# A change to a kernel

A Trainium2 kernel in raw Bass. Each change is traced through the code before it is run; then its result is given, and at the end why.

## The inputs

From the reference program:

~~~python
kernel_name = 'mk_sandwich_d4_jaxref_r8_0198a7'
~~~

The reference program's inputs, by name, type and shape:

~~~text
L0_attn_x: float32 [8, 256, 128]
L0_attn_w_q: float32 [128, 1024]
L0_attn_w_k: float32 [128, 1024]
L0_attn_w_v: float32 [128, 2048]
L0_attn_w_a: float32 [128, 16]
L0_attn_w_b: float32 [128, 16]
L0_attn_w_g: float32 [128, 2048]
L0_attn_w_out: float32 [2048, 128]
L0_attn_A_log: float32 [16]
L0_attn_dt_bias: float32 [16]
L0_attn_conv_q: float32 [1024, 4]
L0_attn_conv_k: float32 [1024, 4]
L0_attn_conv_v: float32 [2048, 4]
L0_attn_norm_w: float32 [128]
L0_ffn_wqkv: float32 [2, 128, 1536]
L0_ffn_q_scale: float32 [2, 64]
L0_ffn_k_scale: float32 [2, 64]
L0_ffn_wo: float32 [2, 512, 128]
L0_ffn_ln_g: float32 [2, 128]
L0_ffn_ln_b: float32 [2, 128]
L0_ffn_w1: float32 [2, 128, 682]
L0_ffn_b1: float32 [2, 682]
L0_ffn_w2: float32 [2, 341, 128]
L0_ffn_b2: float32 [2, 128]
L1_attn_W1_q: float32 [64, 256]
L1_attn_W2_q: float32 [64, 256]
L1_attn_W1_k: float32 [64, 128]
L1_attn_W2_k: float32 [64, 128]
L1_attn_Wv: float32 [128, 128]
L1_attn_bv: float32 [128]
L1_attn_Wo: float32 [128, 128]
L1_attn_bo: float32 [128]
L1_ffn_w1_w: float32 [512, 128]
L1_ffn_w1_s: float32 [512]
L1_ffn_w2_w: float32 [512, 128]
L1_ffn_w2_s: float32 [512]
L1_ffn_h1_w: float32 [512, 512]
L1_ffn_h1_s: float32 [512]
L1_ffn_h2_w: float32 [512, 512]
L1_ffn_h2_s: float32 [512]
L1_ffn_w3_w: float32 [128, 512]
L1_ffn_w3_s: float32 [128]
L2_attn_Wq: float32 [128, 1024]
L2_attn_Wk: float32 [128, 1024]
L2_attn_Wv: float32 [128, 1024]
L2_attn_Wo: float32 [1024, 128]
L2_ffn_gate_W: float32 [128, 8]
L2_ffn_gate_b: float32 [8]
L2_ffn_expert_W: float32 [8, 128, 128]
L2_ffn_expert_b: float32 [8, 128]
L3_attn_ln1_w: float32 [128]
L3_attn_ln1_b: float32 [128]
L3_attn_ln2_w: float32 [128]
L3_attn_ln2_b: float32 [128]
L3_attn_m1_W_in: float32 [512, 128]
L3_attn_m1_conv_w: float32 [256, 4]
L3_attn_m1_conv_b: float32 [256]
L3_attn_m1_W_xp: float32 [136, 256]
L3_attn_m1_W_dt: float32 [256, 8]
L3_attn_m1_dt_b: float32 [256]
L3_attn_m1_A_log: float32 [256, 64]
L3_attn_m1_D: float32 [256]
L3_attn_m1_W_out: float32 [128, 256]
L3_attn_m2_W_in: float32 [512, 128]
L3_attn_m2_conv_w: float32 [256, 4]
L3_attn_m2_conv_b: float32 [256]
L3_attn_m2_W_xp: float32 [136, 256]
L3_attn_m2_W_dt: float32 [256, 8]
L3_attn_m2_dt_b: float32 [256]
L3_attn_m2_A_log: float32 [256, 64]
L3_attn_m2_D: float32 [256]
L3_attn_m2_W_out: float32 [128, 256]
L3_ffn_w_gate: int32 [384, 128]
L3_ffn_w_up: int32 [384, 128]
L3_ffn_w_down: int32 [128, 384]
~~~

## The kernel

This version passes the check below. Parts that the changes do not touch are left out, as marked.

~~~python
from contextlib import ExitStack
import concourse.bass as bass
from concourse import mybir
F32 = mybir.dt.float32
BF16 = mybir.dt.bfloat16
I32 = mybir.dt.int32
ALU = mybir.AluOpType
ACT = mybir.ActivationFunctionType
AXX = mybir.AxisListType.X
P = 128
B, T, D = 8, 256, 128
NT = B * T // P
TPB = T // P
# ... lines 14 to 18 left out
        sb = lambda name, shape, dt=F32: ctx.enter_context(nc.sbuf_tensor(name, shape, dt))
        self.banks = ctx.enter_context(nc.psum_tensor("banks", [P, 8, 512], F32))
        self.bank = [self.banks[:, i, :] for i in range(8)]
        self.X = sb("residual", [P, NT, D])
        self.Y = sb("block_out", [P, NT, D])
        self.HT = sb("norm_featmajor", [P, B, PAD + T])
        self.H = sb("norm", [P, NT, D])
        self.ident = sb("ident", [P, P])
# ... lines 27 to 33 left out
    def sb(self, name, shape, dt=F32):
        return self.ctx.enter_context(self.nc.sbuf_tensor(f"{name}_{self.id}", shape, dt))
# ... lines 36 to 48 left out
def across(ap, n):
    return ap.unsqueeze(1).to_broadcast([ap.shape[0], n, *ap.shape[1:]])
# ... lines 51 to 72 left out
def layer_norm_steps(nc, dve, src, stats, mv, rstd, var_ready, rstd_ready, r, apply):
    HALF = NT // 2
    for half in range(2):
# ... lines 76 to 82 left out
        cols = slice(half * HALF, (half + 1) * HALF)
# ... lines 84 to 88 left out
def normalise(k, add_y=False, make_ht=True, src=None, affine=None, norm=True, meanwhile=None):
# ... lines 90 to 92 left out
    with Part(k) as p:
# ... lines 94 to 97 left out
        H = k.H
# ... lines 99 to 102 left out
        with nc.Block() as block:
# ... lines 104 to 108 left out
            def _(pool):
                nc.gpsimd.memset(half[:], -0.5)
                pool.drain()
                for n in range(2 * rounds):
                    cols = slice(n % 2 * NT // 2, (n % 2 + 1) * NT // 2)
# ... lines 114 to 179 left out
        normalise(k, add_y, meanwhile=weights)
# ... lines 181 to 249 left out
        normalise(k, add_y, meanwhile=weights)
# ... lines 251 to 289 left out
def lay_out_experts(i, d, np):
    E = 8
# ... lines 292 to 297 left out
def ffn_experts(k, add_y):
# ... lines 299 to 301 left out
    with Part(k) as p:
# ... lines 303 to 305 left out
        S, M, W, V = (p.sb(n, [P, NT, E]) for n in ("score", "mask", "weight", "tmp"))
# ... lines 307 to 309 left out
        AT = p.sb("weighted_act", [P, 2, E, D])
# ... lines 311 to 330 left out
        normalise(k, add_y, meanwhile=weights)
# ... lines 332 to 489 left out
def flash_attn(k, add_y):
# ... lines 491 to 493 left out
    HG = 4
    NP = H // HG
    with Part(k) as p:
# ... lines 497 to 502 left out
        S = p.sb("probs", [P, 2, 2, HG, T])
        SW = p.sb("weighted", [P, 2, HG, T])
        PT = p.sb("weighted_keymajor", [P, 2, HG * TPB, P])
        OT = p.sb("heads_out_featmajor", [P, 2, CB, T])
# ... lines 507 to 541 left out
        normalise(k, add_y, meanwhile=weights)
        with nc.Block() as block:
            @block.tensor
            def _(pe):
                pe.wait_ge(loaded, 96)
                def project(b, slot, n, i, o):
                    if i == 0:
                        pe.wait_ge(xb_ready, b + 1)
                    if n < 8:
                        for h in range(2):
                            c = n % 4 * 2 + h
                            mm = nc.tensor.matmul(o[:, h * T:(h + 1) * T], w["qk"[n // 4]][:, c * P:(c + 1) * P], xb[:, slot],
                                                  start=True, stop=True)
                    else:
                        t, h = (n - 8) // 2, (n - 8) % 2
                        mm = nc.tensor.matmul(o, xb[:, slot, t * P:(t + 1) * P], w["v"][:, h * 512:(h + 1) * 512],
# ... lines 558 to 563 left out
                def score(b, slot, j, u):
# ... lines 565 to 568 left out
                    for h in range(HG):
                        c, r = (j * HG + h) // 2, h % 2 * DK
                        mm = nc.tensor.matmul(k.bank[2 * u + h % 2][:, h // 2 * T:(h // 2 + 1) * T],
# ... lines 572 to 574 left out
                def turn(b, slot, j, u):
# ... lines 576 to 579 left out
                    for h in range(HG):
                        for kt in range(TPB):
                            at = h * TPB + kt
                            mm = nc.tensor.transpose(k.bank[4 + at // 4][:, at % 4 * P:(at % 4 + 1) * P],
                                                     SW[:, u, h, kt * P:(kt + 1) * P], k.ident[:])
                    mm.then_inc(turned, 1)
                def last_projection(slot, parts):
                    for n in parts:
                        t, c = n // CB, n % CB
                        mm = nc.tensor.matmul(k.bank[6][:, 256 + t * D:256 + (t + 1) * D], OT[:, slot, c, t * P:(t + 1) * P],
                                              wo[:, c, :], start=c == 0, stop=c == CB - 1)
                    return mm
                def values(b, slot, j, u):
# ... lines 593 to 596 left out
                    for h in range(HG):
                        hd = j * HG + h
                        at = h % 2 * 2 + h // 2
                        for kt in range(TPB):
                            mm = nc.tensor.matmul(k.bank[6][h % 2 * DK:(h % 2 + 1) * DK, h // 2 * P:(h // 2 + 1) * P],
                                                  v2[:, slot, kt, hd * DK:(hd + 1) * DK], PT[:, u, at * TPB + kt, :],
                                                  start=kt == 0, stop=kt == TPB - 1)
                    if u == 1 and j % 2 == 0 and not (isinstance(b, int) and b == 0):
                        mm = last_projection(1 - slot, range(4 * j, 4 * j + 8))
# ... lines 606 to 659 left out
                def out(b, slot, j, u):
                    act.wait_ge(heads, (b * NP + j) * 2 + u + 1)
                    if j == 2 and u == 1 and not (isinstance(b, int) and b == 0):
                        out_block(b - 1)
                    nc.scalar.activation(OT[:, slot, 2 * j:2 * j + 2, u * P:(u + 1) * P],
                                         k.bank[6][:, 0:2 * P].rearrange("p (c t) -> p c t", t=P), ACT.Copy).then_inc(heads_out, 1)
# ... lines 666 to 773 left out
def plucker_attn(k, add_y):
# ... lines 775 to 779 left out
    with Part(k) as p:
# ... lines 781 to 785 left out
        HALF, STEP = H // 2, P + DH
# ... lines 787 to 794 left out
        E = p.sb("probs", [P, 2, 4, T + P])
        rsum = p.sb("rsum", [P // 2, 2, T])
        OT = p.sb("heads_out_featmajor", [P, T])
# ... lines 798 to 801 left out
        ot_ready, final, done = (p.sem(n) for n in ("ot_ready", "final", "done"))
# ... lines 803 to 810 left out
        normalise(k, add_y, meanwhile=weights)
        with nc.Block() as block:
            @block.tensor
            def _(pe):
                pe.wait_ge(loaded, 80)
                def out_of(pe, b, g):
# ... lines 817 to 822 left out
                    for r in range(4):
                        h = 4 * g + r
                        first, last = h % HALF == 0, h % HALF == HALF - 1
# ... lines 826 to 909 left out
            def _(dve):
# ... lines 911 to 946 left out
                def spread(b):
                    if not (isinstance(b, int) and b == 0):
                        dve.wait_ge(heads, b * G)
                    for t in range(TPB):
                        for a in range(2):
                            cols = slice(a * P // 2, (a + 1) * P // 2)
# ... lines 953 to 1068 left out
def window_attention_layer(k, l, add_y):
    nc, H, DK, HALF = k.nc, 8, 64, 32
    CB, HG, NU, W0, W1 = H * DK // P, 4, 2, P, 192
    with Part(k) as p:
# ... lines 1073 to 1082 left out
        S = p.sb("scores", [P, 2, HG, W0 + W1])
        E = p.sb("probs", [P, 2, HG, W0 + T])
# ... lines 1085 to 1088 left out
        OT = p.sb("heads_out_featmajor", [P, CB, T])
# ... lines 1090 to 1119 left out
        with nc.Block() as block:
            @block.tensor
            def _(pe):
# ... lines 1123 to 1181 left out
                def turn_out(b, u):
                    pe.wait_ge(q["heads_out"], b * NU + u + 1)
                    for n in range(2 * TPB):
                        c, t = 2 * u + n // TPB, n % TPB
                        i = nc.tensor.transpose(k.bank[7][:, n * P:(n + 1) * P], O[:, t, c * P:(c + 1) * P], k.ident[:])
                    i.then_inc(q["o_turned"], 1)
# ... lines 1188 to 1218 left out
            def _(act):
                def move_v(b):
                    act.wait_ge(q["read_out"], b * TPB + TPB)
                    after(act, "heads", b * NU)
                    nc.scalar.activation(v[:], raw[:, :, 2, :], ACT.Copy).then_inc(q["v_moved"], 1)
                def read_out(b, t):
# ... lines 1225 to 1228 left out
                    nc.scalar.activation(raw[:, t], k.banks[:, 4:7, :], ACT.Copy).then_inc(q["read_out"], 1)
                def copy_turned(b, n):
                    act.wait_ge(q["turned"], b * 4 + n + 1)
                    nc.scalar.activation(qkT[:, n // 2, :, 0:P], k.bank[n].rearrange("p (c t) -> p c t", c=CB),
                                         ACT.Copy).then_inc(q["t_act"], 1)
# ... lines 1234 to 1242 left out
                def copy_probs(b, u):
                    for n in (0, 1):
                        act.wait_ge(q["p_turned"], (b * NU + u) * 3 + n + 1)
                        nc.scalar.activation(ET[:, u, 4 * n:4 * n + 4, :], k.bank[TB + n].rearrange("p (a t) -> p a t", t=P),
                                             ACT.Copy).then_inc(q["pt_act"], 1)
                def copy_out(b, u):
                    act.wait_ge(q["o_turned"], b * NU + u + 1)
                    nc.scalar.activation(OT[:, 2 * u:2 * u + 2, :], k.bank[7].rearrange("p (c t) -> p c t", t=T),
                                         ACT.Copy).then_inc(q["ot_ready"], 1)
# ... lines 1252 to 1271 left out
            def _(pool):
# ... lines 1273 to 1280 left out
                def front(b):
# ... lines 1282 to 1288 left out
                    for t in range(TPB):
                        pool.wait_ge(q["normed"], b * TPB + t + 1)
                        for a in range(2):
                            g.tensor_tensor(qk[:, t, a], qn[:, t, a], across(tab[:, t, a, 0, :], H), ALU.mult).then_inc(q["turned_part"], 1)
# ... lines 1293 to 1296 left out
            def _(dve):
# ... lines 1298 to 1351 left out
                def out(b, u):
                    dve.wait_ge(q["heads"], b * NU + u + 1)
                    vv.reciprocal(rs[:, u], rs[:, u])
                    dve.drain()
                    for t in range(TPB):
                        i = vv.tensor_tensor(O[:, t, u * 256:(u + 1) * 256].rearrange("p (h d) -> p h d", d=DK),
                                             hout[:, t], over(rs[:, u, :, t], DK), ALU.mult)
                    i.then_inc(q["heads_out"], 1)
                def add_y(b):
                    dve.wait_ge(q["final"], b + 1)
                    y = k.Y[:, bass.ds(b * TPB, TPB), :]
                    vv.tensor_tensor(y, k.bank[7][:, 0:TPB * D].rearrange("p (t d) -> p t d", d=D), y, ALU.add).then_inc(q["y_added"], 1)
                    dve.drain()
# ... lines 1365 to 1393 left out
def window_ffn_layer(k, l):
    nc, KB, CH = k.nc, 3, 512
    NCH, bpc = B * T // CH, CH // T
    with Part(k) as p:
# ... lines 1398 to 1409 left out
        with nc.Block() as block:
# ... lines 1411 to 1435 left out
            def _(dve):
                dve.sem_inc(out, 1)
# ... lines 1438 to 1440 left out
                with dve.Fori(0, NCH) as c:
                    for ob in range(KB):
                        dve.wait_ge(gated, c * KB + ob + 1)
                        nc.vector.scalar_tensor_tensor(out=hid[:, ob, :], in0=k.bank[ob], scalar=b1[:, 0, ob:ob + 1],
                                                       in1=gate[:, ob, :], op0=ALU.add, op1=ALU.mult).then_inc(prod, 1)
                    dve.wait_ge(down, c + 1)
                    y = k.Y[:, bass.ds(c * (CH // P), CH // P), :]
                    nc.vector.tensor_tensor(y, k.bank[6].rearrange("p (t d) -> p t d", d=D), y, ALU.add).then_inc(out, 1)
# ... lines 1449 to 1466 left out
def gated_delta(k, add_y):
    normalise(k, add_y)
    nc, H, DK, DV, HG = k.nc, 16, 64, 128, 4
    NG = H // HG
    NQ = B * NG
    KD, VD = H * DK, H * DV
    TH = NT * H
    LAG, DEPTH, RING, BK, BLOCKS = 2, 4, 4, 16, 8
    with Part(k) as p:
        wq, wk, wv = p.sb("wq", [P, KD]), p.sb("wk", [P, KD]), p.sb("wv", [P, VD])
        wg, wout = p.sb("wg", [P, VD]), p.sb("wout", [P, H, D])
        tri, hide, ident = p.sb("tri", [P, 2, P]), p.sb("hide", [P, P], BF16), p.sb("ident_bf16", [P, P], BF16)
# ... lines 1479 to 1481 left out
        delta_prologue(k, p, dict(wq=wq, wk=wk, wv=wv, wg=wg, wout=wout, tri=tri, hide=hide, ident=ident, merge=merge,
                                  halves=halves, taps=taps, expo=expo, g=g, nbeta=nbeta, lam=lam, nlam=nlam, dlast=dlast))
        qk, v = p.sb("qk", [P, RING, 4, T]), p.sb("v", [P, RING, TPB, HG, DV])
        AT, PT = p.sb("A_turned", [P, RING, TPB, HG, P]), p.sb("QK_turned", [P, RING, TPB, HG, P])
# ... lines 1486 to 1489 left out
        sse, rn = p.sb("norms", [P, RING, TPB, 2 * HG]), p.sb("norm_powers", [P, RING, TPB, 2 * HG])
        snb, sp, rq2 = (p.sb(n, [P, RING, TPB, HG]) for n in ("minus_beta_k", "beta_k", "q_power"))
        Tm, TT = p.sb("inv", [P, 2, TPB, HG, P]), p.sb("inv_turned", [P, 2, TPB, HG, P])
        step4, step5, step6 = (p.sb(f"steps{l}", [P, TPB, HG, P]) for l in (4, 5, 6))
        N, U = p.sb("blocks", [64, BK, BK]), p.sb("blocks_inv", [64, BK, BK])
# ... lines 1495 to 1505 stand in the diff
        def wait(eng, name, n):
            if isinstance(n, int) and n <= 0:
                return
            eng.wait_ge(q[name], n)
        def quads(eng, step, start):
            at = lambda b, hg: (b * NG + hg, b, hg)
            start()
            for s in range(NG):
                step(*[at(0, s - n) if s >= n else None for n in range(DEPTH)])
            with eng.Fori(1, B) as b:
                for s in range(NG):
# ... lines 1517 to 1526 stand in the diff
            @block.sync
            def _(sp_):
                def step(a, x1, x2, x3):
                    if a is not None:
                        qa, b, hg = a
                        wait(sp_, "AP", 2 * qa + 2)
                        for r in range(BLOCKS):
                            rows = slice(r * BK, (r + 1) * BK)
                            sp_.dma_start(blocks[0, r].rearrange("l j i -> j l i"),
                                          AT[rows, hg, :, :, rows].rearrange("j c h i -> j (c h) i")).then_inc(q["passed"], 16)
                        wait(sp_, "passed", 16 * BLOCKS * (qa + 1))
                        wait(sp_, "inverted", qa)
                        sp_.dma_start(N[:], blocks[0].rearrange("r l j i -> (r l) j i")).then_inc(q["there"], 16)
                        wait(sp_, "inverted", qa + 1)
                        wait(sp_, "zeroed", qa + 1)
                        sp_.dma_start(blocks[1].rearrange("r l j i -> (r l) j i"), U[:]).then_inc(q["passing"], 16)
                        wait(sp_, "passing", 16 * (qa + 1))
                        for r in range(BLOCKS):
                            rows = slice(r * BK, (r + 1) * BK)
                            sp_.dma_start(TT[rows, hg % 2, :, :, rows].rearrange("j c h i -> j (c h) i"),
                                          blocks[1, r].rearrange("l j i -> j l i")).then_inc(q["back"], 16)
                quads(sp_, step, lambda: None)
            @block.tensor
            def _(pe):
                mm, tr = nc.tensor.matmul, nc.tensor.transpose
                hd = lambda bank, h: k.bank[bank][:, h * P:(h + 1) * P]
                part = lambda h: slice(h % 2 * 64, h % 2 * 64 + 64)
                def project(a, n):
                    qa, b, hg = a
                    if n < 2:
                        wait(pe, "vtok", 2 * qa - 1 + n)
# ... lines 1558 to 1569 stand in the diff
                    x = k.HT[:, bass.ds(b, 1), PAD:].rearrange("p a t -> p (a t)")
                    for m in range(2):
                        i = mm(k.bank[4 + n % 2][:, m * T:(m + 1) * T], w[:, (first + m) * P:(first + m + 1) * P], x,
                               start=True, stop=True)
                    i.then_inc(q["proj"], 1)
                def decays(a, c):
# ... lines 1576 to 1578 left out
                    mm(k.bank[6 + c], tri[:, 1, :], flat(rD[:, c]), start=True, stop=False)
                    mm(k.bank[6 + c], ident[:], across(hide[:], HG), start=False, stop=True).then_inc(q["Dps"], 1)
                def sum_squares(a):
# ... lines 1582 to 1584 left out
                    for c in range(TPB):
                        for n in range(4):
                            i = mm(k.bank[6][:, c * 8 + n * 2:c * 8 + n * 2 + 2], sq[:, n, c * P:(c + 1) * P], halves[:],
# ... lines 1588 to 1594 left out
                def products(a, c):
# ... lines 1596 to 1601 left out
                    pe.sem_inc(q["through_pe"], 1)
                    cols = slice(c * P, (c + 1) * P)
# ... lines 1604 to 1608 left out
                def turn_v(a, c):
                    qa = a[0]
                    wait(pe, "gate", 2 * (qa - LAG) + c + 1)
                    if c == 0:
                        wait(pe, "silu_v", qa + 1)
                        wait(pe, "conv", 4 * qa + 3)
                    else:
                        wait(pe, "conv", 4 * qa + 4)
                    for h in range(HG):
                        i = tr(hd(4 + c, h), vT[:, h, c * P:(c + 1) * P], k.ident[:])
                    i.then_inc(q["vturn"], 1)
                def merge_y(e, l, c):
# ... lines 1621 to 1625 left out
                        wait(pe, "z", 2 * qe)
                    elif l == 1:
                        wait(pe, "T32", qe + 1)
                    else:
# ... lines 1630 to 1638 stand in the diff
                    s = (16, 32, 64)[l]
# ... lines 1640 to 1657 stand in the diff
                def solve(e, c):
                    qe, b, hg = e
                    wait(pe, "TTc", 4 * qe + 2 + c + 1)
                    if c == 0:
                        wait(pe, "vtok", 2 * qe + 1)
                    else:
                        wait(pe, "w1", qe + 1)
                    for h in range(HG):
                        i = mm(hd(c, h), TT[:, hg % 2, c, h, :], v[:, hg, c, h, :], start=True, stop=True)
                    i.then_inc(q["dps"], 1)
                def outputs(e, c):
# ... lines 1669 to 1672 left out
                    for h in range(HG):
                        i = mm(hd(2, h), PT[:, hg, c, h, :], v[:, hg, c, h, :], start=True, stop=True)
                    i.then_inc(q["Ops"], 1)
                def state(e):
                    qe, b, hg = e
                    wait(pe, "wd", qe + 1)
                    for n in range(2):
                        i = mm(k.bank[1][:, n * 256:(n + 1) * 256], ktok[:, hg, n, :],
                               wd[:, 2 * n:2 * n + 2, :].rearrange("p h d -> p (h d)"), start=True, stop=True)
                    i.then_inc(q["Sps"], 1)
                def from_state(e):
                    qe, b, hg = e
                    wait(pe, "S", qe + 1)
                    wait(pe, "TTc", 4 * qe + 4)
                    pe.sem_inc(q["through_pe"], 1)
                    for w in range(2):
                        for h in range(HG):
                            n = h // 2
                            i = mm(k.bank[h % 2 * 3][:, w * 256 + n * P:w * 256 + (n + 1) * P], qk[part(h), hg, 2 - 2 * w + n, P:],
                                   S[part(h), n, :], start=True, stop=True)
                    i.then_inc(q["KSQS"], 1)
                def turn_y(a, e, c):
                    qe = e[0]
                    wait(pe, "y", 2 * qe + c + 1)
                    if c == 0:
                        wait(pe, "gate", 2 * qe + 1)
                        if a is not None:
# ... lines 1700 to 1722 stand in the diff
                    if x3:
                        turn_y(x1, x3, 0)
                    if x1:
                        turn_v(x1, 1)
                    if x2:
                        merge_y(x2, 0, 0)
                        merge_y(x2, 0, 1)
                        merge_t(x2, 0, 0)
                        merge_t(x2, 0, 1)
# ... lines 1732 to 1739 stand in the diff
                    if x0:
                        project(x0, 1)
                    if x3:
                        turn_y(x0, x3, 1)
                    if x2:
                        merge_t(x2, 1, 0)
                        merge_t(x2, 1, 1)
# ... lines 1747 to 1753 stand in the diff
                        merge_t(x2, 2, 0)
                    if x0:
                        sum_squares(x0)
                    if x2:
# ... lines 1758 to 1773 left out
                        solve(x2, 1)
                        project_gate(x0, x2, 1)
                    if x0:
                        turn_v(x0, 0)
# ... lines 1778 to 1783 stand in the diff
                def tap3(a, n):
                    qa, b, hg = a
                    wait(act, "proj", 4 * qa + n + 1)
                    if n == 0:
# ... lines 1788 to 1791 left out
                    act.sem_inc(q["through_act"], 1)
                    first = (hg * 2, 8 + hg * 2, 16 + hg * 4, 18 + hg * 4)[n]
                    for m in range(2):
                        dst = (qk[:, hg, m], qk[:, hg, 2 + m], vT[:, m], vT[:, 2 + m])[n]
                        i = fn(dst, k.bank[4 + n % 2][:, m * T:(m + 1) * T], ACT.Identity, scale=taps[:, first + m, 3:4])
                    i.then_inc(q["tap3"], 1)
                def exp_decay(a, c):
                    qa = a[0]
                    wait(act, "Dps", 2 * qa + c + 1)
                    fn(flat(Dm[:, c]), k.bank[6 + c], ACT.Exp).then_inc(q["Dexp"], 1)
                def silu_qk(a):
                    qa, b, hg = a
                    wait(act, "conv", 4 * qa + 2)
                    wait(act, "ssps", qa)
                    x = qk[:, hg].rearrange("p n t -> p (n t)")
                    fn(x, x, ACT.Silu).then_inc(q["silu_qk"], 1)
                def square_qk(a):
# ... lines 1809 to 1812 left out
                    fn(sq[:].rearrange("p n t -> p (n t)"), x, ACT.Square).then_inc(q["sq"], 1)
                def silu_v(a):
                    wait(act, "conv", 4 * a[0] + 4)
                    x = vT[:].rearrange("p n t -> p (n t)")
                    fn(x, x, ACT.Silu).then_inc(q["silu_v"], 1)
                def copy_k(a):
                    qa, b, hg = a
                    wait(act, "kturn", qa + 1)
                    fn(ktok[:, hg].rearrange("p n t -> p (n t)"), k.bank[7][:, 0:2 * P], ACT.Copy).then_inc(q["ktok"], 1)
                def copy_v(a, c):
                    qa, b, hg = a
                    wait(act, "vturn", 2 * qa + c + 1)
                    wait(act, "rn", qa + 1)
                    act.sem_inc(q["through_act"], 1)
                    for h in range(HG):
                        i = fn(v[:, hg, c, h, :], k.bank[4 + c][:, h * P:(h + 1) * P], ACT.Identity,
                               scale=rn[:, hg, c, HG + h:HG + h + 1])
                    i.then_inc(q["vtok"], 1)
# ... lines 1831 to 1838 stand in the diff
                    wait(act, "y", 2 * (qe - 1) + c + 1)
                    fn(flat(gate[:, c]), k.bank[4 + c], ACT.Silu).then_inc(q["gate"], 1)
                def scale_z(e, c):
# ... lines 1842 to 1844 left out
                    act.sem_inc(q["through_act"], 1)
                    for h in range(HG):
                        i = fn(v[:, hg, c, h, :], k.bank[c][:, h * P:(h + 1) * P], ACT.Identity, scale=sp[:, hg, c, h:h + 1])
                    i.then_inc(q["z"], 1)
                def copy_o(e):
                    qe, b, hg = e
                    wait(act, "Ops", 2 * qe + 1)
                    wait(act, "wd", qe + 1)
                    act.sem_inc(q["through_act"], 1)
                    fn(flat(v[:, hg, 0]), k.bank[2], ACT.Copy)
                    wait(act, "osum", 2 * qe)
                    fn(flat(sqo[:]), k.bank[2], ACT.Square).then_inc(q["O0"], 1)
                def square_o(e):
# ... lines 1858 to 1860 left out
                    fn(flat(sqo[:]), flat(v[:, hg, 1]), ACT.Square).then_inc(q["Osq"], 1)
# ... lines 1862 to 1868 left out
                def copy_y(e, c):
                    qe = e[0]
                    wait(act, "yTps", 2 * qe + c + 1)
                    fn(flat(yT[:, c]), k.bank[4], ACT.Copy).then_inc(q["yT"], 1)
# ... lines 1873 to 1913 left out
            def _(pool):
                tt = nc.gpsimd.tensor_tensor
                def alone():
                    pool.sem_inc(q["through_pool"], 1)
                def col(x, e, c):
                    return x[:, bass.ds(e[1] * (TPB * H) + e[2] * HG + c * H, HG)]
                def mask_g(a):
                    qa = a[0]
                    for c in range(TPB):
                        wait(pool, "Dps", 2 * (qa - 1) + c + 1)
                        alone()
                        tt(rD[:, c], across(tri[:, 0, :], HG), over(col(g, a, c), P), ALU.mult).then_inc(q["rD"], 1)
                def zero(a):
# ... lines 1927 to 1929 left out
                    nc.gpsimd.memset(TT[:, hg % 2], 0.0).then_inc(q["zeroed"], 1)
                def invert(a):
                    qa = a[0]
                    wait(pool, "there", 16 * (qa + 1))
                    wait(pool, "back", 16 * BLOCKS * qa)
# ... lines 1935 to 1946 left out
                    i.then_inc(q["inverted"], 1)
                def norm_powers(a):
# ... lines 1949 to 1951 left out
                    tt(rn[:, hg].rearrange("p c h -> p (c h)"), sse[:, hg].rearrange("p c h -> p (c h)"), expo[:],
                       ALU.pow).then_inc(q["rn"], 1)
                def weigh(e):
# ... lines 1955 to 1958 left out
                    tt(wd[:], v[:, hg, 0], over(col(dlast, e, 0), DV), ALU.mult).then_inc(q["wd"], 1)
                def gate_y(e, c):
# ... lines 1961 to 1970 left out
                    tt(v[:, hg, c], v[:, hg, c], gate[:, c], ALU.mult).then_inc(q["y"], 1)
                def step(x0, x1, x2, x3):
                    if x0:
                        mask_g(x0)
                    if x3:
                        weigh(x3)
                    if x1:
                        norm_powers(x1)
                    if x3:
                        gate_y(x3, 0)
                    if x1:
                        zero(x1)
                    if x3:
                        gate_y(x3, 1)
                    if x1:
                        invert(x1)
                quads(pool, step, lambda: pool.wait_ge(q["ready"], 2))
            @block.vector
            def _(dve):
# ... lines 1990 to 2001 stand in the diff
                    return x[:, bass.ds(e[1] * (TPB * H) + (e[2] * HG + c * H + h), 1)]
                def load_x(a):
                    qa, b, hg = a
                    wait(dve, "gps", 2 * (qa - LAG))
                    dve.sem_inc(q["through_dve"], 1)
                    vv.tensor_copy(xb[:], k.HT[:, bass.ds(b, 1), PAD:].rearrange("p a t -> p (a t)")).then_inc(q["xb"], 1)
                def conv(a, n):
                    qa, b, hg = a
                    wait(dve, "tap3", 4 * qa + n + 1)
                    first = (hg * 2, 8 + hg * 2, 16 + hg * 4, 18 + hg * 4)[n]
                    for j in (2, 1, 0):
                        back = 3 - j
                        for m in range(2):
                            dst = (qk[:, hg, m], qk[:, hg, 2 + m], vT[:, m], vT[:, 2 + m])[n]
                            i = stt(out=dst[:, back:], in0=k.bank[4 + n % 2][:, m * T:(m + 1) * T - back],
                                    scalar=taps[:, first + m, j:j + 1], in1=dst[:, back:], op0=ALU.mult, op1=ALU.add)
                        if j:
                            dve.drain()
                    i.then_inc(q["conv"], 1)
# ... lines 2021 to 2027 left out
                def turn_16(e):
                    qe, b, hg = e
                    wait(dve, "back", 16 * BLOCKS * (qe + 1))
                    wait(dve, "Yps", 6 * (qe - 1))
                    dve.sem_inc(q["through_dve"], 1)
# ... lines 2033 to 2039 left out
                def add_4(e, c):
# ... lines 2041 to 2043 left out
                    tt(t, packed(2 + c, 16), t, ALU.add).then_inc(q["TT4"], 1)
                def step_5(e, c):
# ... lines 2046 to 2048 left out
                    vv.tensor_copy(step5[96:128, c, :, 64:96], y[96:128, :, 1, :]).then_inc(q["Ystep"], 1)
                def turn_64(e):
                    qe, b, hg = e
                    wait(dve, "TTc", 4 * qe + 2)
                    vv.transpose(Tm[32:64, hg % 2, :, :, 0:32].rearrange("p c h t -> p (c h) t"),
                                 TT[0:32, hg % 2, :, :, 32:64].rearrange("p c h t -> p (c h) t")).then_inc(q["T64"], 1)
                def step_6(e, c):
                    wait(dve, "Yps", 6 * e[0] + 4 + c + 1)
                    vv.tensor_copy(step6[64:128, c, :, 0:64], packed(c, 64)[64:128, :, 0, :]).then_inc(q["Ystep"], 1)
# ... lines 2058 to 2072 left out
                def mask_products(a, c):
# ... lines 2074 to 2077 left out
                    dve.sem_inc(q["through_dve"], 1)
# ... lines 2079 to 2086 left out
                def subtract_memory(e):
                    qe, b, hg = e
                    wait(dve, "KSQS", qe + 1)
                    wait(dve, "vtok", 2 * qe + 2)
                    dve.sem_inc(q["through_dve"], 1)
                    for h in range(HG):
                        ks = k.bank[h % 2 * 3][:, h // 2 * P:(h // 2 + 1) * P]
                        i = stt(out=v[:, hg, 1, h, :], in0=ks, scalar=col(nlam, e, 1, h), in1=v[:, hg, 1, h, :],
                                op0=ALU.mult, op1=ALU.add)
                    i.then_inc(q["w1"], 1)
                def add_o(e):
                    qe, b, hg = e
                    wait(dve, "Ops", 2 * qe + 2)
                    dve.sem_inc(q["through_dve"], 1)
# ... lines 2101 to 2104 left out
                    tt(v[:, hg, 1], k.bank[2].rearrange("p (h t) -> p h t", h=HG), v[:, hg, 1], ALU.add).then_inc(q["O1"], 1)
                def sum_o(e, c):
                    qe, b, hg = e
                    wait(dve, "O0" if c == 0 else "Osq", qe + 1)
                    vv.tensor_reduce(os_[:, c], sqo[:], AXX, ALU.add)
                    dve.drain()
# ... lines 2111 to 2122 stand in the diff
                    if x2:
                        step_4(x2, 0)
                    if x3:
                        sum_o(x3, 1)
                    if x2:
                        step_4(x2, 1)
                        add_4(x2, 0)
# ... lines 2130 to 2137 stand in the diff
                        step_5(x2, 0)
                        step_5(x2, 1)
                    if x0:
                        conv(x0, 1)
                    if x2:
                        turn_64(x2)
                        step_6(x2, 0)
                    if x0:
# ... lines 2146 to 2152 stand in the diff
                        conv(x0, 3)
                        mask_products(x0, 0)
                    if x2:
                        subtract_memory(x2)
                        sum_o(x2, 0)
                    if x0:
                        mask_products(x0, 1)
                    if x1:
                        turn_16(x1)
# ... lines 2162 to 2167 stand in the diff
    with Part(k) as own:
        z, e, u, l, r = (own.sb(n, [P, NT, H]) for n in ("z", "e", "u", "l", "r"))
        hide, nw = own.sb("hide_f32", [P, P]), own.sb("norm_w", [P, 1])
        names = ("small", "rest", "ab", "z", "exped", "u", "logged", "alog", "g", "cum", "lam")
# ... lines 2172 to 2174 left out
        with nc.Block() as block:
            @block.sync
            def _(sp):
# ... lines 2178 to 2182 left out
                for n in ("wq", "wk", "wv", "wg", "wout", "merge", "halves", "taps", "expo"):
# ... lines 2184 to 2212 left out
            def _(dve):
# ... lines 2214 to 2216 left out
                v.tensor_tensor(z[:], ab[:, :, 0:H], across(al[:, 1, :], NT), ALU.add).then_inc(q["z"], 1)
# ... lines 2218 to 2238 left out
                v.tensor_copy(m["ident"][:], k.ident[:])
# ... lines 2240 to 2242 left out
def lay_out_mamba(i, d, np):
    E, N, R = 2 * D, 64, D // 16
# ... lines 2245 to 2269 left out
        normalise(k, add_y, meanwhile=weights)
# ... lines 2271 to 2279 left out
def add_norm_to_input(k, p, affine):
# ... lines 2281 to 2284 left out
    with nc.Block() as block:
        @block.gpsimd
        def _(pool):
            nc.gpsimd.memset(half[:], -0.5)
            pool.drain()
            for n in range(2):
                cols = slice(n * NT // 2, (n + 1) * NT // 2)
                pool.wait_ge(var_ready, n + 1)
                nc.gpsimd.tensor_tensor(rstd[:, cols], rstd[:, cols], half[:, cols], ALU.pow).then_inc(rstd_ready, 1)
# ... lines 2294 to 2306 left out
SCH = 512
# ... lines 2308 to 2322 left out
    m["wout"] = p.sb("w_out", [P, SE, D])
    return m
def mamba_inputs(k, m, mem):
# ... lines 2326 to 2328 left out
    with Part(k) as p:
# ... lines 2330 to 2339 left out
        with nc.Block() as block:
# ... lines 2341 to 2374 left out
            def _(act):
                act.wait_ge(q["loaded"], 112)
                for blk in (0, 1):
                    if blk == 1:
                        act.wait_ge(q["conved"], 1)
                    for c in range(SNC):
                        act.wait_ge(q["proj"], blk * 4 + c + 1)
                        nc.scalar.activation(xsrc[:, 2 * c:2 * c + 2, :], k.bank[blk * 4 + c].rearrange("p (b t) -> p b t", b=2),
                                             ACT.Copy).then_inc(q["xp_out"], 1)
# ... lines 2384 to 2402 left out
            def _(dve):
# ... lines 2404 to 2424 left out
                for c in range(SNC):
                    cols = slice(c * SCH, (c + 1) * SCH)
# ... lines 2427 to 2445 left out
                    v.tensor_copy(dtlo[:, cols], k.bank[c % 2 * 4 + 3][0:R, :]).then_inc(q["bc_read"], 1)
# ... lines 2447 to 2469 left out
def mamba_scan(k, m, mem):
# ... lines 2471 to 2473 left out
    with Part(k) as p:
# ... lines 2475 to 2500 left out
        with nc.Block() as block:
            @block.tensor
            def _(pe):
                pe.wait_ge(q["zeroed"], 1)
                def row(c, n, part, which, bank, ready):
                    cols = bass.ds(c * SCH, SCH)
# ... lines 2507 to 2545 left out
            def _(act):
# ... lines 2547 to 2550 left out
                def decay(c, n, s):
                    act.wait_ge(q["scanned"], c * SN + n + 3)
                    act.sem_inc(q["through_act"], 1)
# ... lines 2554 to 2558 left out
                def copy_b(c, n, s):
                    act.wait_ge(q["b_ready"], c * SN + n + 1)
                    act.wait_ge(q["dbx_ready"], c * SN + n + 1)
                    nc.scalar.activation(bsb[:, s, :], k.bank[BBANK], ACT.Copy).then_inc(q["bsb_ready"], 1)
# ... lines 2563 to 2589 left out
                    pool.sem_inc(q["through_pool"], 1)
# ... lines 2591 to 2597 left out
                    pool.sem_inc(q["through_pool"], 1)
# ... lines 2599 to 2684 left out
        normalise(k, add_y=True, make_ht=False)
# ... lines 2686 to 2719 left out
~~~

## The check

Each version is built for the chip and then run in the instruction-level simulator with its race detector on. The run must end, and the outputs must be finite and agree with the reference within bounds. A version can fail by a data race, a semaphore race, a deadlock, NaN or inf, wrong values, a read of memory that it has not written, or a refusal by the build. The simulator fills memory that was never written with NaN and refuses most reads of bytes that still belong to an earlier tile.

## Change 1, to the kernel above

~~~diff
--- before.py
+++ after.py
@@ -1495,11 +1495,12 @@
         tmp = p.sb("block_products", [64, BK, BK])
         wd, S = p.sb("weighted", [P, HG, DV]), p.sb("state", [P, 2, DV])
         gate, yT = p.sb("gate", [P, TPB, HG, DV]), p.sb("y_featmajor", [P, TPB, HG, P])
+        acc = p.sb("batch_out_featmajor", [P, T])
         sqo, os_, of = p.sb("out_squares", [P, HG, DV]), p.sb("out_norms", [P, TPB, HG]), p.sb("out_factors", [P, TPB, HG])
         names = ("ready", "proj", "Dps", "Yps", "TTps", "ssps", "kturn", "gps", "dps", "Ops", "Sps", "KSQS", "kkq", "vturn", "yTps",
                  "fin", "tap3", "Dexp", "silu_qk", "sq", "silu_v", "gate", "TTc", "z", "S", "vtok", "ktok", "yT", "Osq", "O0",
                  "xb", "conv", "T16", "Ystep", "TT4", "T32", "T64", "ss", "sp", "AP", "w1", "O1", "osum", "done", "rD", "zeroed",
-                 "inverted", "passed", "passing", "rn", "wd", "y", "there", "back", "through_pe", "through_pool", "through_act", "through_dve")
+                 "inverted", "passed", "passing", "rn", "wd", "y", "yturn", "yout", "there", "back", "through_pe", "through_pool", "through_act", "through_dve")
         q = {n: p.sem(n) for n in names}
         flat = lambda a: a.rearrange("p h t -> p (h t)")
         blocks = nc.dram_tensor("delta_blocks", (2, BLOCKS, TPB * HG, BK, BK), F32).ap()
@@ -1517,10 +1518,15 @@
                     step(*[at(b, s - n) if s >= n else at(b - 1, s - n + NG) for n in range(DEPTH)])
             for s in range(DEPTH - 1):
                 step(*[at(B - 1, NG + s - n) if n > s else None for n in range(DEPTH)])
+        def first(x):
+            return isinstance(x[1], int) and x[1] == 0
         def even(a, s):
             return a.rearrange("p h (n two s) -> p h n two s", two=2, s=s)[:, :, :, 0, :]
         def odd(a, s):
             return a.rearrange("p h (n two s) -> p h n two s", two=2, s=s)[:, :, :, 1, :]
+        def halves_of(a, s):
+            a = a.rearrange("p (n two s) -> p n two s", two=2, s=s)
+            return a[:, :, 0, :], a[:, :, 1, :]
         def packed(bank, s):
             return k.bank[bank][:, 0:HG * 64].rearrange("p (h n s) -> p h n s", h=HG, s=s)
         with nc.Block() as block:
@@ -1558,12 +1564,13 @@
                     if n == 0:
                         wait(pe, "yT", 2 * (qa - LAG - 1) + 1)
                     elif n == 1:
-                        wait(pe, "done", 2 * (qa - LAG - 1) + 1)
+                        if hg == NG - 1:
+                            wait(pe, "yout", b)
                     elif n == 2:
                         wait(pe, "yT", 2 * (qa - LAG))
                         wait(pe, "conv", 4 * qa + 1)
                     else:
-                        wait(pe, "done", 2 * (qa - LAG))
+                        wait(pe, "done", qa - LAG)
                         wait(pe, "conv", 4 * qa + 2)
                     pe.sem_inc(q["through_pe"], 1)
                     w, first = ((wq, hg * 2), (wk, hg * 2), (wv, hg * 4), (wv, hg * 4 + 2))[n]
@@ -1630,9 +1637,18 @@
                         wait(pe, "T64", qe + 1)
                     pe.sem_inc(q["through_pe"], 1)
                     for h in range(HG):
-                        i = mm(k.bank[c][:, h * 64:(h + 1) * 64].rearrange("p (n s) -> p n s", s=s), AT[:, hg, c, h, :],
-                               Tm[:, hg % 2, c, h, :].rearrange("p (n two s) -> p n two s", two=2, s=s)[:, :, 0, :],
-                               start=True, stop=True)
+                        cols = slice(h * 64, (h + 1) * 64)
+                        t = Tm[:, hg % 2, c, h, :]
+                        if l == 0:
+                            i = mm(k.bank[c][:, cols].rearrange("p (n s) -> p n s", s=s), AT[:, hg, c, h, :], halves_of(t, s)[0],
+                                   start=True, stop=True)
+                        elif l == 1:
+                            for n in range(2):
+                                r = slice(64 * n, 64 * n + 64)
+                                i = mm(k.bank[c][r, h * 64 + 32 * n:h * 64 + 32 * n + 32], AT[r, hg, c, h, r], t[r, 64 * n:64 * n + 32],
+                                       start=True, stop=True)
+                        else:
+                            i = mm(k.bank[c][64:128, cols], AT[0:64, hg, c, h, 64:], t[0:64, 0:64], start=True, stop=True)
                     i.then_inc(q["Yps"], 1)
                 def merge_t(e, l, c):
                     qe, b, hg = e
@@ -1640,18 +1656,30 @@
                     wait(pe, "Ystep", 6 * qe + 2 * l + c + 1)
                     if l == 2:
                         wait(pe, "TTc", 4 * qe + c + 1)
+                    pe.sem_inc(q["through_pe"], 1)
                     for h in range(HG):
-                        i = mm(k.bank[2 + c][:, h * 64:(h + 1) * 64].rearrange("p (n s) -> p n s", s=s),
-                               (step4, step5, step6)[l][:, c, h, :],
-                               TT[:, hg % 2, c, h, :].rearrange("p (n two s) -> p n two s", two=2, s=s)[:, :, 1, :],
-                               start=True, stop=True)
+                        cols = slice(h * 64, (h + 1) * 64)
+                        t = TT[:, hg % 2, c, h, :]
+                        if l == 0:
+                            i = mm(k.bank[2 + c][:, cols].rearrange("p (n s) -> p n s", s=s), step4[:, c, h, :], halves_of(t, s)[1],
+                                   start=True, stop=True)
+                        elif l == 1:
+                            for n in range(2):
+                                r = slice(64 * n, 64 * n + 64)
+                                i = mm(k.bank[2 + c][r, h * 64 + 32 * n:h * 64 + 32 * n + 32], step5[r, c, h, r],
+                                       t[r, 64 * n + 32:64 * n + 64], start=True, stop=True)
+                        else:
+                            i = mm(k.bank[2 + c][0:64, cols], step6[64:, c, h, 0:64], t[64:, 64:], start=True, stop=True)
                     i.then_inc(q["TTps"], 1)
                 def project_gate(a, e, c):
                     qe, b, hg = e
                     if a is not None:
                         wait(pe, "conv", 4 * a[0] + 3 + c)
                     else:
-                        wait(pe, "yT" if c == 0 else "done", 2 * qe)
+                        if c == 0:
+                            wait(pe, "yT", 2 * qe)
+                        else:
+                            wait(pe, "done", qe)
                     wait(pe, "xb", b + 1)
                     pe.sem_inc(q["through_pe"], 1)
                     mm(k.bank[4 + c], xb[:, c * P:(c + 1) * P], wg[:, hg * 512:(hg + 1) * 512], start=True, stop=True).then_inc(q["gps"], 1)
@@ -1700,23 +1728,31 @@
                             wait(pe, "vtok", 2 * a[0] + 1)
                     elif a is not None:
                         wait(pe, "conv", 4 * a[0] + 1)
+                    else:
+                        wait(pe, "yT", 2 * qe + 1)
                     for h in range(HG):
                         i = tr(hd(4, h), v[:, e[2], c, h, :], k.ident[:])
                     i.then_inc(q["yTps"], 1)
-                def out(a, e, c):
+                def out(a, x1, e):
                     qe, b, hg = e
-                    wait(pe, "yT", 2 * qe + c + 1)
-                    if c == 0:
+                    wait(pe, "yT", 2 * qe + 2)
+                    if a is not None:
+                        wait(pe, "conv", 4 * a[0] + 2)
+                    else:
                         wait(pe, "gate", 2 * qe + 2)
-                        if a is not None:
-                            wait(pe, "vtok", 2 * a[0] + 2)
-                    else:
-                        wait(pe, "done", 2 * qe + 1)
-                        if a is not None:
-                            wait(pe, "conv", 4 * a[0] + 2)
+                        if x1 is not None:
+                            wait(pe, "vtok", 2 * x1[0] + 2)
                     for h in range(HG):
-                        i = mm(k.bank[5][:, 0:D], yT[:, c, h, :], wout[:, hg * HG + h, :], start=h == 0, stop=h == HG - 1)
+                        i = mm(k.bank[5][:, 0:T].rearrange("p (c t) -> p c t", c=TPB), wout[:, hg * HG + h, :], yT[:, :, h, :],
+                               start=h == 0, stop=h == HG - 1)
                     i.then_inc(q["fin"], 1)
+                def turn_out(x1, b):
+                    wait(pe, "done", (b + 1) * NG)
+                    if x1 is not None:
+                        wait(pe, "vtok", 2 * x1[0] + 2)
+                    for t in range(TPB):
+                        i = tr(k.bank[5][:, t * P:(t + 1) * P], acc[:, t * P:(t + 1) * P], k.ident[:])
+                    i.then_inc(q["yturn"], 1)
                 def step(x0, x1, x2, x3):
                     if x0:
                         decays(x0, 0)
@@ -1732,8 +1768,8 @@
                     if x0:
                         project(x0, 0)
                         decays(x0, 1)
-                    if x3:
-                        out(x1, x3, 0)
+                    if x3 and x3[2] == 0 and not first(x3):
+                        turn_out(x1, x3[1] - 1)
                     if x2:
                         merge_y(x2, 1, 0)
                         merge_y(x2, 1, 1)
@@ -1747,7 +1783,7 @@
                     if x0:
                         project(x0, 2)
                     if x3:
-                        out(x0, x3, 1)
+                        out(x0, x1, x3)
                     if x2:
                         merge_y(x2, 2, 0)
                         merge_y(x2, 2, 1)
@@ -1778,6 +1814,7 @@
                     if x2:
                         outputs(x2, 1)
                 quads(pe, step, lambda: pe.wait_ge(q["ready"], 2))
+                turn_out(None, B - 1)
             @block.scalar
             def _(act):
                 fn = nc.scalar.activation
@@ -1831,8 +1868,13 @@
                 def copy_t(e, l, c):
                     qe, b, hg = e
                     wait(act, "TTps", 6 * qe + 2 * l + c + 1)
-                    s = (16, 32, 64)[l]
-                    fn(odd(TT[:, hg % 2, c], s), packed(2 + c, s), ACT.Copy).then_inc(q["TTc"], 1)
+                    if l == 1:
+                        t = packed(2 + c, 32)
+                        fn(TT[0:32, hg % 2, c, :, 32:64], t[0:32, :, 0, :], ACT.Copy)
+                        i = fn(TT[64:96, hg % 2, c, :, 96:128], t[64:96, :, 1, :], ACT.Copy)
+                    else:
+                        i = fn(TT[0:64, hg % 2, c, :, 64:128], packed(2 + c, 64)[0:64, :, 0, :], ACT.Copy)
+                    i.then_inc(q["TTc"], 1)
                 def silu_gate(e, c):
                     qe = e[0]
                     wait(act, "gps", 2 * qe + c + 1)
@@ -1990,12 +2032,10 @@
                 vv = nc.vector
                 tt, stt = vv.tensor_tensor, vv.scalar_tensor_tensor
                 def start():
-                    vv.memset(k.Y[:], 0.0)
                     vv.memset(Tm[:], 0.0)
                     vv.memset(step4[:], 0.0)
                     vv.memset(tmp[:], 0.0)
-                    for s in (step5, step6):
-                        vv.tensor_copy(s[:].rearrange("p c h t -> p (c h) t"), across(k.ident[:], TPB * HG))
+                    vv.memset(step5[:], 0.0)
                     dve.drain()
                     vv.engine_nop().then_inc(q["ready"], 2)
                 def col(x, e, c, h):
@@ -2111,12 +2151,19 @@
                     tt(os_[:, c], os_[:, c], rq2[:, hg, c], ALU.mult)
                     dve.drain()
                     vv.tensor_scalar_add(os_[:, c], os_[:, c], 1e-5).then_inc(q["osum"], 1)
-                def add_y(e, c):
+                def add_y(e):
                     qe, b, hg = e
-                    wait(dve, "fin", 2 * qe + c + 1)
+                    wait(dve, "fin", qe + 1)
+                    y = k.bank[5][:, 0:T]
+                    if hg == 0:
+                        i = vv.tensor_copy(acc[:], y)
+                    else:
+                        i = tt(acc[:], y, acc[:], ALU.add)
+                    i.then_inc(q["done"], 1)
+                def copy_out(b):
+                    wait(dve, "yturn", b + 1)
                     dve.sem_inc(q["through_dve"], 1)
-                    y = k.Y[:, bass.ds(b * TPB + c, 1), :].rearrange("p a d -> p (a d)")
-                    tt(y, k.bank[5][:, 0:D], y, ALU.add).then_inc(q["done"], 1)
+                    vv.tensor_copy(k.Y[:, bass.ds(b * TPB, TPB), :].rearrange("p a d -> p (a d)"), k.bank[5][:, 0:T]).then_inc(q["yout"], 1)
                 def step(x0, x1, x2, x3):
                     if x0 and x0[2] == LAG:
                         load_x(x0)
@@ -2130,8 +2177,8 @@
                         add_4(x2, 1)
                         dve.drain()
                         turn_blocks(x2, "T32")
-                    if x3:
-                        add_y(x3, 0)
+                    if x3 and x3[2] == 0 and not first(x3):
+                        copy_out(x3[1] - 1)
                     if x0:
                         conv(x0, 0)
                     if x2:
@@ -2146,7 +2193,7 @@
                         conv(x0, 2)
                         norms(x0)
                     if x3:
-                        add_y(x3, 1)
+                        add_y(x3)
                     if x2:
                         step_6(x2, 1)
                     if x0:
@@ -2162,6 +2209,7 @@
                     if x2:
                         add_o(x2)
                 quads(dve, step, start)
+                copy_out(B - 1)
 def delta_prologue(k, p, m):
     nc, H, TH = k.nc, 16, NT * 16
     wab, al = p.sb("wab", [P, 2 * H]), p.sb("alog_dtbias", [P, 2, H])
~~~

### Trace

1. The diff, in order.
 - New `acc` [P, T] F32, and semaphores `yturn` and `yout`.
 - New helpers `first` and `halves_of`.
 - `project` waits: n == 1 uses `yout` only at hg 3; n == 3 uses `done` at `qa - LAG`.
 - `merge_y` and `merge_t` levels 1 and 2: half-size matmuls on banks c and 2 + c.
 - `project_gate` waits change. `turn_y` gains a `yT` wait.
 - `out` is merged into one 256-column product in bank 5, with weights stationary. `turn_out` transposes `acc` into bank 5.
 - `copy_t` copies sub-blocks only.
 - `start`: the memset of `k.Y` and the identity fill of `step5` and `step6` go; `step5` is zeroed.
 - `add_y` accumulates into `acc`; `copy_out` writes `k.Y`.

2. Space and semaphores. `acc` adds 256 * 4 = 1024 bytes per partition. Lines 1479-1481 and 1486-1489 are left out, so the total cannot be formed. The visible buffers (32 KiB of weights, 64 KiB of rings, 16 KiB of `Tm`/`TT`, 12 KiB of steps) are large, so some risk stays open. The name list becomes 60, under the 256 semaphores on the core in the Trainium skill's overview, of which some are reserved.

3. Does anything call `copy_t` at level 0, where the new `else` would be wrong? `merge_t` at level 2 waits `TTc` for `4 * qe + c + 1`, and `solve` waits `4 * qe + 2 + c + 1`. That is four increments per quad, so levels 1 and 2 with c = 0, 1. Level 0 goes through `add_4`. Closed by those counts.

4. Level 1 values. `merge_y` n = 1 computes `AT[64:128, 64:128].T @ Tm[64:128, 64:96]` into rows 64:128, columns h*64+32 onward. `step_5` copies `y[96:128, :, 1, :]`, the same place. Terms dropped against the full product are Tm rows outside the 64-block, zero in a block-diagonal inverse and from `vv.memset(Tm[:], 0.0)`. `merge_t` multiplies `step5[r, c, h, r]` by TT's odd 32 columns. The removed identity used to carry the diagonal block through; now `copy_t` writes only `TT[0:32, ..., 32:64]` and `TT[64:96, ..., 96:128]`, leaving the diagonal in place. `packed(2 + c, 32)` index 0 and index 1 match columns h*64 and h*64+32. Closed.

5. Level 2 values. `bank[c][64:128]` gets `AT[0:64, 64:].T @ Tm[0:64, 0:64]`. `step_6` copies exactly `[64:128, :, 0, :]` into `step6[64:128, ..., 0:64]`. `merge_t` reads only `step6[64:, c, h, 0:64]`, so the uninitialised rest of `step6` is never touched. Its product lands in rows 0:64, and `copy_t` moves it to `TT[0:64, ..., 64:128]`. The `TT` operand at 64: needs level 1's copy, held by the `TTc` wait. Closed.

6. PSUM collisions among the half-size matmuls. Level 1, n = 0 uses row tile 0 and partitions 0:64; n = 1 uses row tile 64 and partitions 64:128, in one bank. The Trainium skill's PSUM page measures the error for different row tiles in one bank and quadrant; these quadrants are disjoint. The same page quotes the vendor more strictly, per bank, so a small doubt stays. Level 2 uses one row tile per call. Every matmul has `start=True, stop=True`, so no partial sum is lost to a bit clear. Operands start at 0 or 64 on both sides, and outputs at 0 or 64. Legal.

7. Does `copy_t`'s single increment cover both activations at level 1? ScalarE is a strict FIFO queue by the skill's PSUM page, with the wait in front of the first and the increment on the second. `turn_64` waits `TTc` 4*qe + 2 before reading `TT[0:32, ..., 32:64]`. Closed.

8. Bank 5 in a middle step, x0 = (b, 3), x1 = (b, 2), x2 = (b, 1), x3 = (b, 0), qe = 4b, qa = 4b + 3.
 - `turn_v(x1, 1)` writes after `gate` 2*qe + 2.
 - `turn_out(x1, b - 1)` waits `done` 4b and `vtok` 2*(4b+2)+2, so `acc` is complete and `copy_v` has read bank 5.
 - `project(x0, 1)` waits `yout` b; `copy_out(b - 1)` gives the b-th increment.
 - `out(x0, x1, x3)` waits `conv` 4*qa + 2, after both readers of that projection, and `yT` 2*qe + 2.
 - `project(x0, 3)` waits `done` qa - 2 = qe + 1, which is this quad's `add_y`.
 - `project_gate(x0, x2, 1)` waits `conv` 4*qa + 4.
 All writers follow the previous reader. For hg 0 to 2 no `turn_out` occurs, and `vtok` 2*qa covers n == 1.

9. First and last trips. In the static start, s = 3 gives x3 = (0, 0, 0); `first` skips both sides, and `yout` 0 is skipped as an int. In the loop b = 1..7, s = 3 gives seven turns on each engine. In the tail x3 has hg 1, 2, 3 and no turn. `turn_out(None, B - 1)` waits `done` 32, the total of one per quad; `copy_out(B - 1)` waits `yturn` 8. In the tail, `out` with a None waits `gate` and, while x1 exists, `vtok`; `project_gate` waits `done` qe, which is x3's count. Closed.

10. `acc` hazards. `add_y` at hg 0 overwrites `acc`; could `turn_out` still be reading? It waits `fin`, from `out`, issued after `turn_out` on the tensor queue, whose matmuls complete in order by the skill. Successive `add_y` calls have `dve.drain()` in `conv` or `sum_o` between them. Closed.

11. `yT` hazards. `out` reads both halves late. The next quad's `copy_y(.., 0)` waits for `yTps` of `turn_y`, which follows `out` on the tensor queue. In the tail bank 4's second transpose now waits `yT` 2*qe + 1. Closed.

12. Layout. `out` gives [D, tokens]: `wout[:, hg*HG+h, :]` stationary, `yT[:, :, h, :]` moving, 256 columns within one bank. Transposing `acc` by 128 columns gives tokens on partitions, and `copy_out` writes two token tiles of `k.Y`. All eight batches are written, so the removed memset of `k.Y` leaves nothing unset.

13. Cycle check. `copy_out` sits before `conv(x0, 0)`, where `add_y(x3, 0)` stood, and needs `turn_out`, which itself waits the previous step's `done` and x1's `vtok`. The old `out(x1, x3, 0)` waited on `vtok` through x0's count, at the same place. `project(x0, 1)` waits on `yout`, which needs no later projection. `add_y(x3)` needs `out`, which needs `conv` n = 1, earlier on the vector queue. No cycle in the printed lines.

14. Weighing. No certain fault was found. The riskiest new access is `turn_out` into bank 5 between `turn_v` and `project(x0, 1)`; it is closed by `wait(pe, "yout", b)` and the `vtok` wait. Residual doubts, in order: unseen space, and two row tiles sharing a bank in disjoint quadrants. The forecast is a pass.

Verdict before the run: it passes the check (chance of passing: 80 in 100).

### Result

The version passed the check. It also gave the right result on a Trainium2 chip.

## Why change 1 passed

A near version failed with a data race:

~~~text
PsumBankConflict: PSUM bank conflict (core 0): PE WRITE(banks) and the earlier Activation READ(banks) both use PSUM bank 4, partitions 0-31, and nothing orders them: the earlier instruction is Activation instruction #1404 and engine PE is only synchronized with Activation instructions through #1399.
Prior Instruction I-3354 : ACT Activation wait:S[yTps_3]>=59 out=[dt.float32@y_featmajor_3_set:[[1024, 128], [1, 512]]] in=[dt.float32@banks_set+2048:[[4096, 128], [1, 512]], 0, 1, 0] func=ActivationFunctionType.Copy  update:S[yT_3]++1
[cut]
~~~

From that version to this one:

~~~diff
--- before.py
+++ after.py
@@ -1729,4 +1729,6 @@
                     elif a is not None:
                         wait(pe, "conv", 4 * a[0] + 1)
+                    else:
+                        wait(pe, "yT", 2 * qe + 1)
                     for h in range(HG):
                         i = tr(hd(4, h), v[:, e[2], c, h, :], k.ident[:])
~~~

The rule, from the message and the Trainium skill's PSUM page, is that two engines must not touch one bank and quadrant unordered. `turn_y` writes bank 4 for c = 0, `copy_y` reads it, and `turn_y` for c = 1 overwrites it. The passing kernel ran `out(x1, x3, 0)` between the two, and its `wait(pe, "yT", 2 * qe + c + 1)` held the tensor engine until the first copy ended. The change merges the two `out` calls and moves them behind both transposes, so that wait goes.

While `x0` exists, `project(x0, 0)` stands between them and waits `yT` for 2 * (qa - LAG - 1) + 1. With qa = qe + 3 this is 2 * qe + 1, so bank 4 is already free. In the tail `x0` is None and no `project` call stands between the two transposes. The new `else` branch, `wait(pe, "yT", 2 * qe + 1)`, fills exactly that gap.

The near version lacks only this branch. Its message names a PE write against an Activation read of bank 4 waiting `yTps` >= 59. Since 2 * qe + c + 1 = 59 gives qe = 29, c = 0, this is batch 7, hg 1: x3 of the first tail step, the first with no `x0`.

The trace in hindsight. The forecast was right. Step 11 decided it: "In the tail bank 4's second transpose now waits `yT` 2*qe + 1". It names the line but does not derive why only the tail needs it; step 14 ranks bank 5 as riskier. Step 13 is false in "waited on `vtok` through x0's count": the call was `out(x1, x3, 0)`, so `wait(pe, "vtok", 2 * a[0] + 2)` used x1's count. Step 2 left the space total open because lines were left out; the passing build settles it. Step 6 left open two row tiles sharing a bank in disjoint quadrants; the chip run gave the right result with them, so that doubt is settled for this kernel.

To carry over. When a consumer is moved or merged past a later write to the same PSUM bank, list the waits it carried and check that each is still met, separately in the pipeline's tail where the stages that repeat the wait are absent.
